# A change to a kernel

A Trainium2 kernel in raw Bass. Each change is traced through the code before it is run; then its result is given, and at the end why.

## The inputs

From the reference program:

~~~python
kernel_name = 'mk_flamingo_gated_d1_seqx_r4_56dd21'
~~~

The reference program's inputs, by name, type and shape:

~~~text
x: float32 [4, 512, 256]
ctx_768: float32 [4, 1601, 192]
g_xattn: float32 [1]
g_ffn: float32 [1]
L0_xattn_Wq: float32 [256, 256]
L0_xattn_bq: float32 [256]
L0_xattn_Wk: float32 [192, 256]
L0_xattn_bk: float32 [256]
L0_xattn_Wv: float32 [192, 256]
L0_xattn_bv: float32 [256]
L0_xattn_W1: float32 [256, 512]
L0_xattn_b1: float32 [512]
L0_xattn_W2: float32 [512, 256]
L0_xattn_b2: float32 [256]
L0_ffn_Wg_s: float32 [512, 256]
L0_ffn_Wu_s: float32 [512, 256]
L0_ffn_Wd_s: float32 [256, 512]
L0_ffn_Wg: float32 [8, 512, 256]
L0_ffn_Wu: float32 [8, 512, 256]
L0_ffn_Wd: float32 [8, 256, 512]
L0_ffn_Wr: float32 [8, 256]
L0_ffn_rb: float32 [8]
~~~

## The kernel

This version passes the check below. Parts that the changes do not touch are left out, as marked.

~~~python
from contextlib import ExitStack
import numpy as np
import concourse.bass as bass
from concourse import mybir
ALU = mybir.AluOpType
ACT = mybir.ActivationFunctionType
AX = mybir.AxisListType
F32 = mybir.dt.float32
F32R = mybir.dt.float32r
I32 = mybir.dt.int32
U32 = mybir.dt.uint32
P = 128
B, N, D = 4, 512, 256
M, C = 1601, 192
H, HD = 16, 16
F1 = 512
E = 8
DMA_RING = 4096
EPS = 1e-5
SCALE = HD ** -0.5
NT = N // P
TT = B * NT
# ... lines 23 to 28 stand in the diff
FK = F2 // P
TOP = 2
NBLK = (TOP * B * N - E) // P + E
NXB = 4
NYG = 4
STK = 3 * HD
# ... lines 35 to 53 stand in the diff
        for n, chunk in enumerate(chunks):
            at = start + n * MT // len(chunks)
            if at < 0:
                prologue.append(chunk)
            else:
                jobs[at].append(chunk)
        jobs[start + MT].append(("MX", u))
    for u in range(UNITS):
        b, hg = divmod(u, 4)
        extra = {}
# ... lines 64 to 83 stand in the diff
        def kept(name, shape):
            return whole.enter_context(nc.sbuf_tensor(name, shape, F32))
        x1 = kept("x1", [P, TT, D])
        stats, mv = kept("stats", [P, TT, 6]), kept("mv", [P, TT, 2])
        veps, power, rstd = kept("veps", [P, TT]), kept("power", [P, TT]), kept("rstd", [P, TT])
        tg = kept("tg", [P, 2])
        ident = kept("ident", [P, P])
        xg_dram = nc.dram_tensor("sorted_x", (NBLK * P, D), F32).ap()
        yg_dram = nc.dram_tensor("sorted_y", (NBLK * P, D), F32).ap()
        attention(nc, I, x1, stats, mv, veps, power, rstd, tg, ident, xg_dram)
        experts(nc, I, O, x1, stats, mv, veps, power, rstd, tg, ident, xg_dram, yg_dram)
def rstd_on_pool(nc, pool, tiles, mv, veps, rstd, power, ready, at, done, before):
    n = tiles.stop - tiles.start
    pool.wait_ge(ready, at)
    nc.gpsimd.tensor_scalar(veps[:, tiles], mv[:, tiles, 1], EPS, None, ALU.add).then_inc(done, 1)
    pool.wait_ge(done, before + 1)
    nc.gpsimd.tensor_tensor(rstd[:, tiles], veps[:, tiles], power[:, 0:n], ALU.pow).then_inc(done, 1)
def attention(nc, I, x1, stats, mv, veps, power, rstd, tg, ident, xg_dram):
    prologue, steps, epilogue = schedule()
    order = list(prologue)
    for _, _, jobs in steps:
        order += jobs
    order += epilogue
    slot_of = {job: n for n, job in enumerate(order)}
    leading = [job for job in order if job[0] in ("Q", "K")]
    def hi_count(job):
        return leading.index(job) + 1
    def count(job):
        return slot_of[job] + 1
    with ExitStack() as ctx:
        def sb(name, shape, dt=F32):
# ... lines 115 to 121 stand in the diff
        sel = sb("sel", [P, 4])
        wq = sb("wq", [P, 2, D])
        wk0, wk1 = sb("wk0", [P, D]), sb("wk1", [C - P, D])
# ... lines 125 to 131 stand in the diff
        xnT = sb("xnT", [P, 2, N])
        qc = sb("qc", [P, 2, 2, N], F32R)
        kc = sb("kc", [P, 2, 2, MP], F32R)
        vp = sb("vp", [P, 2, MT, H, VW])
        kst = [sb(f"kst{i}", [P, 2, MP], F32R) for i in range(NKB)]
        qst = [sb(f"qst{i}", [P, 4, N], F32R) for i in range(NKB)]
        zrow = sb("zrow", [4, P])
        zeros = sb("zeros", [P, D])
        mpart = sb("mpart", [P, 4, NT, 4])
        mx = sb("mx", [P, 4, NT])
        mneg = sb("mneg", [16, P], F32R)
        probs = sb("probs", [P, NPB, 4, N])
# ... lines 144 to 155 stand in the diff
        spread_ready = sem("spread_ready")
        hi_ready = sem("hi_ready")
        xn_ready = sem("xn_ready")
        ring_full, ring_free = sem("ring_full"), sem("ring_free")
        dve_part = sem("dve_part")
        stack_loaded = [sem(f"stack_loaded{i}") for i in range(NKB)]
        row_loaded = [sem(f"row_loaded{i}") for i in range(NKB)]
        mx_ready = sem("mx_ready")
        st_full, exp_done, pv_done, pv_free = sem("st_full"), sem("exp_done"), sem("pv_done"), sem("pv_free")
        x1_ready = sem("x1_ready")
        zeroed = sem("zeroed")
        STACK_LOADS = 16 * 4 * 7
        block = ctx.enter_context(nc.Block())
        @block.sync
        def _(sp):
            for b in range(B):
                sp.dma_start(x1[:, b * NT:(b + 1) * NT, :],
# ... lines 173 to 190 stand in the diff
                    for j in range(2):
                        head = 4 * hg + 2 * p + j
                        dt, r = head // 8, HD * (head % 8)
                        for g, (qpart, kpart) in enumerate(((0, 0), (0, 1), (1, 0))):
                            at = 64 * j + HD * g
                            sp.dma_start(kst[u % NKB][at:at + HD, p, :].bitcast(F32),
                                         kc[r:r + HD, dt, kpart, :].bitcast(F32)).then_inc(stack_loaded[u % NKB], 16)
                            sp.dma_start(qst[u % NKB][at:at + HD, 2 * p + j, :].bitcast(F32),
                                         qc[r:r + HD, dt, qpart, :].bitcast(F32)).then_inc(stack_loaded[u % NKB], 16)
                        at = 64 * j + STK
                        sp.dma_start(qst[u % NKB][at:at + 1, 2 * p + j, :].rearrange("o (t n) -> o t n", n=P).bitcast(F32),
                                     zrow[:]).then_inc(stack_loaded[u % NKB], 16)
            def load_rows(u):
                sp.wait_ge(ring_free, count(("MX", u)))
                for h in range(4):
# ... lines 206 to 212 stand in the diff
            load_stacks(1)
            load_rows(0)
            load_ctx(1)
            for u in range(UNITS):
# ... lines 217 to 226 stand in the diff
            nc.gpsimd.memset(power[:], -0.5)
            nc.gpsimd.memset(ident[:], 0.0).then_inc(pool_ready, 1)
            nc.gpsimd.memset(sel[:], 0.0).then_inc(pool_ready, 1)
            pool.wait_ge(pool_ready, 2)
            nc.gpsimd.affine_select(out=ident[:], in_=ident[:], compare_op=ALU.not_equal, fill=1.0, base=0,
# ... lines 232 to 238 stand in the diff
            for i in range(NKB):
                nc.gpsimd.memset(qst[i][:].bitcast(F32), 0.0)
                last = nc.gpsimd.memset(kst[i][:].bitcast(F32), 1.0)
            last.then_inc(pool_ready, 1)
            def make_rstd(b):
                rstd_on_pool(nc, pool, slice(b * NT, (b + 1) * NT), mv, veps, rstd, power, var_ready, b + 1,
                             rstd_ready, 2 * b)
            make_rstd(0)
            make_rstd(1)
            for u in range(UNITS):
                if u % 4 == 1 and u // 4 + 2 < B:
                    make_rstd(u // 4 + 2)
                pool.wait_ge(ring_free, count(("SUM", u)))
                nc.gpsimd.tensor_copy(rspread[:], rden[:, :, :, None].to_broadcast([P, NT, 4, 32])
                                      ).then_inc(spread_ready, 1)
        @block.scalar
        def _(act):
# ... lines 256 to 261 stand in the diff
                             (b1[:], I["b1"]),
                             (bv[:], I["bv"].partition_broadcast(P)),
                             (b2[:], I["b2"].partition_broadcast(P)),
# ... lines 265 to 271 stand in the diff
                if u > 0:
                    act.wait_ge(ring_free, count(("DIV", u - 1)))
                nc.scalar.activation(osb[:], pv_ps[:], ACT.Copy).then_inc(pv_free, 1)
            def take_hi(job):
# ... lines 276 to 293 stand in the diff
            for u in range(UNITS):
                for mt in range(MT):
                    w, m = key_rows(mt), MT * u + mt
                    for h in range(4):
                        act.wait_ge(st_full, 4 * m + h + 1)
                        if h == 0 and m >= NPB:
                            act.wait_ge(pv_done, m - NPB + 1)
                        nc.scalar.activation(probs[0:w, m % NPB, h, :], st_ps[0:w, (4 * m + h) % NST, :], ACT.Exp,
                                             scale=SCALE).then_inc(exp_done, 1)
                    if mt == 0 and u > 0:
                        take_pv(u - 1)
                    for job in steps[m][2]:
                        take_hi(job)
            take_pv(UNITS - 1)
        @block.tensor
# ... lines 309 to 383 stand in the diff
                if mt == 0 and h == 0:
                    pe.wait_ge(row_loaded[u % NKB], 64 * (u // NKB + 1))
                if idx >= NST:
                    pe.wait_ge(exp_done, idx - NST + 1)
                nc.tensor.matmul(st_ps[0:w, idx % NST, :], kst[u % NKB][:, h // 2, mt * P:mt * P + w],
                                 qst[u % NKB][:, h, :], start=True, stop=True).then_inc(st_full, 1)
            def pv(m):
                u, mt = divmod(m, MT)
                b, hg = divmod(u, 4)
# ... lines 393 to 424 stand in the diff
        def _(dve):
            parts = [0]
            def own(ins):
                parts[0] += 1
                ins.then_inc(dve_part, 1)
                dve.wait_ge(dve_part, parts[0])
            nc.vector.memset(pv_ps[:], 0.0).then_inc(pv_free, 1)
            def statistics(b):
                dve.wait_ge(x_loaded[b], 16)
                for i in range(b * NT, (b + 1) * NT):
                    last = nc.vector.bn_stats(stats[:, i, :], x1[:, i, :])
                own(last)
                for i in range(b * NT, (b + 1) * NT):
# ... lines 438 to 444 stand in the diff
                    i = b * NT + t
                    nc.vector.tensor_scalar(xn[:, t, :], x1[:, i, :], mv[:, i, 0:1], rstd[:, i:i + 1],
# ... lines 447 to 525 stand in the diff
                                                       ).then_inc(x1_ready, 1)
            for job in prologue:
                do(job)
            for u, mt, jobs in steps:
                for job in jobs:
                    do(job)
            for job in epilogue:
                do(job)
def experts(nc, I, O, x1, stats, mv, veps, power, rstd, tg, ident, xg_dram, yg_dram):
    with ExitStack() as ctx:
        def sb(name, shape, dt=F32):
            return ctx.enter_context(nc.sbuf_tensor(name, shape, dt))
        def sem(name):
            return ctx.enter_context(nc.semaphore(name))
        gu_ps = ctx.enter_context(nc.psum_tensor("gu_ps", [P, 2, 2, 512], F32))
        ht_ps = ctx.enter_context(nc.psum_tensor("ht_ps", [P, 2, 512], F32))
        y_ps = ctx.enter_context(nc.psum_tensor("y_ps", [P, 512], F32))
        t_ps = ctx.enter_context(nc.psum_tensor("t_ps", [P, 512], F32))
        xn2 = sb("xn2", [P, TT, D])
        xn2T = sb("xn2T", [P, 2, TT * P])
        acc = sb("acc", [P, TT, D])
        wgu_s, wd_s = sb("wgu_s", [P, 2, 2 * F2]), sb("wd_s", [P, FK, D])
        wgu = sb("wgu", [P, E, 2, 2 * F2])
        wd = sb("wd", [P, E, FK, D])
        wr, rb = sb("wr", [P, 2, E]), sb("rb", [P, E])
        lower, ones = sb("lower", [P, P]), sb("ones", [P, P])
        count_i, count_f = sb("count_i", [P, NBLK], I32), sb("count_f", [P, NBLK])
        thr = sb("thr", [P, TT])
        tri_i, tri = sb("tri_i", [P, E, E], I32), sb("tri", [P, E, E])
        logit = sb("logit", [P, TT, E])
        prob = sb("prob", [P, TT, E])
        top = sb("top", [P, TT, 8])
        top_i, top_f = sb("top_i", [P, TT, 8], U32), sb("top_f", [P, TT, 8])
        hot = sb("hot", [P, 2, TT, E])
        cnt = sb("cnt", [P, TT, E])
        pos = sb("pos", [P, TT, E])
        total, nblk, base = sb("total", [P, E]), sb("nblk", [P, E]), sb("base", [P, E])
        over = sb("over", [P, E, TT])
        below = sb("below", [P, E, E])
        past = sb("past", [P, NBLK, E])
        owner_f, owner = sb("owner_f", [P, NBLK]), sb("owner", [P, NBLK], I32)
        pick = sb("pick", [P, TT, E])
        slot_f, slot_i = sb("slot_f", [P, 2, TT]), sb("slot_i", [P, 2, TT], I32)
        s_sb, h_sb = sb("s_sb", [P, 2, F2]), sb("h_sb", [P, 2, F2])
        hT = sb("hT", [P, 2, FK, P])
        xb, xbT = sb("xb", [P, NXB, D]), sb("xbT", [P, 2, 2, P])
        ysb = sb("ysb", [P, NXB, D])
        yg = sb("y_back", [P, NYG, 2, D])
        w_s, w_e = sem("w_s"), [sem(f"w_e{e}") for e in range(E)]
        r_loaded = sem("r_loaded")
        consts = sem("consts")
        ln = sem("ln")
        sq = sem("sq")
        xn2_ready, turned, xn2T_ready = sem("xn2_ready"), sem("turned"), sem("xn2T_ready")
        logits_full, logits_ready, exp_ready = sem("logits_full"), sem("logits_ready"), sem("exp_ready")
        cnt_ready, rank_full, slots_ready = sem("cnt_ready"), sem("rank_full"), sem("slots_ready")
        step = sem("step")
        scattered = sem("scattered")
        gu_full, silu_done, h_ready = sem("gu_full"), sem("silu_done"), sem("h_ready")
        ht_full, ht_copied, y_full, y_out = sem("ht_full"), sem("ht_copied"), sem("y_full"), sem("y_out")
        t_full, xt_ready = sem("t_full"), sem("xt_ready")
        xb_loaded = [sem(f"xb_loaded{i}") for i in range(NXB)]
        y_stored = [sem(f"y_stored{i}") for i in range(NXB)]
        gathered = [sem(f"gathered{i}") for i in range(NYG)]
        combined, out_done = sem("combined"), sem("out_stored")
        JOBS = TT + NBLK
        block = ctx.enter_context(nc.Block())
        @block.sync
        def _(sp):
            sp.dma_start(wr[:], I["WrT"].rearrange("(k p) e -> p k e", p=P)).then_inc(r_loaded, 16)
            sp.dma_start(rb[:], I["rb"].partition_broadcast(P)).then_inc(r_loaded, 16)
            def load_expert(e, gu, down, done):
                for k in range(2):
                    rows = slice(k * P, (k + 1) * P)
                    sp.dma_start(gu[:, k, 0:F2], I["WgT"][e, rows, :]).then_inc(done, 16)
                    sp.dma_start(gu[:, k, F2:2 * F2], I["WuT"][e, rows, :]).then_inc(done, 16)
                sp.dma_start(down, I["WdT"][e].rearrange("(k p) n -> p k n", p=P)).then_inc(done, 16)
# ... lines 603 to 605 left out
            def load_block(r):
                if r >= NXB:
                    sp.wait_ge(t_full, r - NXB + 1)
                sp.dma_start(xb[:, r % NXB, :], xg_dram[r * P:(r + 1) * P, :]).then_inc(xb_loaded[r % NXB], 16)
            sp.wait_ge(scattered, 16 * 2 * TT)
            for r in range(NXB - 1):
                load_block(r)
            for r in range(NBLK):
                if r + NXB - 1 < NBLK:
                    load_block(r + NXB - 1)
                sp.wait_ge(y_out, TT + r + 1)
                sp.dma_start(yg_dram[r * P:(r + 1) * P, :], ysb[:, r % NXB, :]).then_inc(y_stored[r % NXB], 16)
            for t in range(TT):
                sp.wait_ge(combined, t + 1)
                sp.dma_start(O["out"][t // NT, (t % NT) * P:(t % NT + 1) * P, :], x1[:, t, :]).then_inc(out_done, 16)
            sp.wait_ge(out_done, 16 * TT)
        @block.gpsimd
        def _(pool):
# ... lines 624 to 629 left out
            rstd_on_pool(nc, pool, slice(0, TT), mv, veps, rstd, power, ln, 1, sq, 0)
# ... lines 631 to 646 left out
        def _(act):
# ... lines 648 to 666 left out
        def _(pe):
            owners = {}
            for g in range(TT // 4):
# ... lines 670 to 672 left out
                for k in range(2):
                    for t in range(4):
                        last = nc.tensor.transpose(gu_ps[:, g % 2, k, t * P:(t + 1) * P],
                                                   xn2[:, 4 * g + t, k * P:(k + 1) * P], ident[:])
# ... lines 677 to 684 left out
            def ranks():
# ... lines 686 to 688 left out
                at, n = TT * E, TT * E
                nc.tensor.matmul(t_ps[:, at:at + E], lower[:], flat[:, 0:E], start=True, stop=True)
                nc.tensor.matmul(t_ps[:, at + E:at + n], lower[:], flat[:, E:n], start=True, stop=False)
                for s in range(TT - 1, 0, -1):
                    nc.tensor.matmul(t_ps[:, at + s * E:at + n], ones[:], flat[:, 0:n - s * E],
                                     start=False, stop=(s == 1))
                for t in range(TT):
                    last = nc.tensor.matmul(t_ps[:, at + n:at + n + E], ones[:], cnt[:, t, :],
                                            start=(t == 0), stop=(t == TT - 1))
                last.then_inc(rank_full, 1)
            def turn_block(r):
# ... lines 700 to 702 left out
                for k in range(2):
                    last = nc.tensor.transpose(t_ps[:, k * P:(k + 1) * P], xb[:, r % NXB, k * P:(k + 1) * P], ident[:])
# ... lines 705 to 726 left out
            def turn_hidden(i):
# ... lines 728 to 730 left out
                for k in range(FK):
                    last = nc.tensor.transpose(ht_ps[:, i % 2, k * P:(k + 1) * P], h_sb[:, i % 2, k * P:(k + 1) * P],
                                               ident[:])
                last.then_inc(ht_full, 1)
            def down(i):
# ... lines 736 to 739 left out
                for k in range(FK):
                    w = wd_s[:, k, :] if r < 0 else wd[:, bass.ds(owners[r], 1), k, :]
                    last = nc.tensor.matmul(y_ps[:, 0:D], hT[:, i % 2, k, :], w, start=(k == 0), stop=(k == FK - 1))
# ... lines 743 to 755 left out
        def _(dve):
# ... lines 757 to 768 left out
            for t in range(TT):
                nc.vector.tensor_scalar(xn2[:, t, :], x1[:, t, :], mv[:, t, 0:1], rstd[:, t:t + 1],
                                        ALU.subtract, ALU.mult).then_inc(xn2_ready, 1)
# ... lines 772 to 776 left out
            nc.vector.tensor_scalar(thr[:], count_f[:, 0:TT], float(P), None, ALU.mult)
# ... lines 778 to 780 left out
            nc.vector.tensor_tensor(logit[:], t_ps[:, 0:TT * E].rearrange("p (t e) -> p t e", e=E),
                                    rb[:, None, :].to_broadcast([P, TT, E]), ALU.add).then_inc(logits_ready, 1)
            dve.wait_ge(exp_ready, 1)
            own(nc.vector.tensor_scalar(logit[:], prob[:], 1.0, None, ALU.add))
            own(nc.vector.reciprocal(prob[:], logit[:]))
# ... lines 786 to 796 left out
            nc.vector.tensor_tensor(cnt[:], hot[:, 0], hot[:, 1], ALU.add).then_inc(cnt_ready, 1)
            def make_slots():
# ... lines 799 to 802 left out
                own(nc.vector.tensor_reduce(nblk[:], over[:], AX.X, ALU.add))
                own(nc.vector.tensor_tensor(below[:], tri[:], nblk[:, None, :].to_broadcast([P, E, E]), ALU.mult))
                own(nc.vector.tensor_reduce(base[:], below[:], AX.X, ALU.add))
                own(nc.vector.tensor_tensor(past[:, :, 0:E - 1], count_f[:, :, None].to_broadcast([P, NBLK, E - 1]),
                                            base[:, None, 1:E].to_broadcast([P, NBLK, E - 1]), ALU.is_ge))
                own(nc.vector.tensor_reduce(owner_f[:], past[:, :, 0:E - 1], AX.X, ALU.add))
                own(nc.vector.tensor_copy(owner[:], owner_f[:]))
                own(nc.vector.tensor_scalar(base[:], base[:], float(P), None, ALU.mult))
                own(nc.vector.tensor_tensor(pos[:], t_ps[:, TT * E:2 * TT * E].rearrange("p (t e) -> p t e", e=E),
                                            base[:, None, :].to_broadcast([P, TT, E]), ALU.add))
                for c in range(2):
                    own(nc.vector.tensor_tensor(pick[:], hot[:, c], pos[:], ALU.mult))
                    own(nc.vector.tensor_reduce(slot_f[:, c], pick[:], AX.X, ALU.add))
                nc.vector.tensor_copy(slot_i[:], slot_f[:]).then_inc(slots_ready, 1)
            def hidden(i):
# ... lines 818 to 820 left out
                nc.vector.tensor_tensor(h_sb[:, i % 2, :], s_sb[:, i % 2, :], gu_ps[:, i % 2, 1, :],
                                        ALU.mult).then_inc(h_ready, 1)
# ... lines 823 to 827 left out
            def take_y(i):
# ... lines 829 to 836 left out
                nc.vector.tensor_copy(dst, y_ps[:, 0:D]).then_inc(y_out, 1)
# ... lines 838 to 847 left out
            for t in range(TT):
                dve.wait_ge(gathered[t % NYG], 32 * (t // NYG + 1))
                for c in range(2):
                    own(nc.vector.scalar_tensor_tensor(out=acc[:, t, :], in0=yg[:, t % NYG, c, :],
                                                       scalar=top[:, t, c:c + 1], in1=acc[:, t, :],
                                                       op0=ALU.mult, op1=ALU.add))
                nc.vector.scalar_tensor_tensor(out=x1[:, t, :], in0=acc[:, t, :], scalar=tg[:, 1:2],
                                               in1=x1[:, t, :], op0=ALU.mult, op1=ALU.add).then_inc(combined, 1)
def score_at(q):
    return q * SCH if q < 3 else MP - SCH
# ... lines 858 to 861 left out
_INS = {
    "x": ("x", None), "g_xattn": ("g_xattn", None), "g_ffn": ("g_ffn", None),
    "Wq": ("L0_xattn_Wq", None), "bq": ("L0_xattn_bq", "columns"),
    "Wk": ("L0_xattn_Wk", None), "bk": ("L0_xattn_bk", "columns"),
    "Wv": ("L0_xattn_Wv", None), "bv": ("L0_xattn_bv", None),
    "W1": ("L0_xattn_W1", None), "b1": ("L0_xattn_b1", "columns"),
    "W2": ("L0_xattn_W2", None), "b2": ("L0_xattn_b2", None),
# ... lines 869 to 873 left out
def kernel(**inputs):
# ... lines 875 to 878 left out
    for name, (source, turned) in _INS.items():
# ... lines 880 to 886 left out
        aps[name] = nc.dram_tensor(f"in_{name}", a.shape, mybir.dt.from_np(a.dtype), kind="ExternalInput").ap()
    out = nc.dram_tensor("out_0", (B, N, D), F32, kind="ExternalOutput").ap()
# ... lines 889 to 891 left out
~~~

## The check

Each version is built for the chip and then run in the instruction-level simulator with its race detector on. The run must end, and the outputs must be finite and agree with the reference within bounds. A version can fail by a data race, a semaphore race, a deadlock, NaN or inf, wrong values, a read of memory that it has not written, or a refusal by the build. The simulator fills memory that was never written with NaN and refuses most reads of bytes that still belong to an earlier tile.

## Change 1, to the kernel above

~~~diff
--- before.py
+++ after.py
@@ -23,6 +23,7 @@
 MT = (M + P - 1) // P
 MP = 1604
 KCH = MP // 4
+VJOBS = (MT + 1) // 2
 SCH = 402
 UNITS = B * H // 4
 F2 = 512
@@ -35,19 +36,20 @@
 NKB = 3
 NPB = 2
 LEAD = 2
+NSLOT = 4
 NST = 3
 VW = HD + 1
 def key_rows(mt):
     return min(P, M - mt * P)
 def schedule():
     def proj(b):
-        return ([("XT", b), ("Q", b)] + [("K", b, dt, half) for dt in range(2) for half in range(2)],
-                [("V", b, g) for g in range((MT + 3) // 4)])
+        return ([("XT", b, dt) for dt in range(2)] + [("Q", b, dt) for dt in range(2)],
+                [("K", b, dt, q) for dt in range(2) for q in range(4)],
+                [("V", b, g) for g in range(VJOBS)])
     def scores(u):
-        return [("S", u, p, t, q) for p in range(2) for t in range(NT) for q in range(4)]
-    qk, v = proj(0)
-    first = scores(0)
-    prologue = qk + v + first + [("MX", 0)]
+        return [("S", u, h, t, q) for h in range(4) for t in range(NT) for q in range(4)]
+    qj, k, v = proj(0)
+    prologue = qj + k + v + scores(0) + [("MX", 0)]
     jobs = [[] for _ in range(UNITS * MT)]
     for u in range(1, UNITS):
         chunks, start = scores(u), MT * (u - 1) - LEAD
@@ -64,20 +66,26 @@
         if u > 0:
             extra[1], extra[2] = [("SUM", u - 1)], [("DIV", u - 1)]
         if hg == 0 and b > 0:
-            extra[5], extra[7] = [("W1", b - 1, 0)], [("W1", b - 1, 1)]
-            extra[9] = [("W2", b - 1)]
+            for f in range(F1 // P):
+                extra[5 + f] = [("W1", b - 1, f)]
+            extra[10], extra[11] = [("W2", b - 1, 0)], [("W2", b - 1, 1)]
         if b + 1 < B:
-            qk, v = proj(b + 1)
+            qj, k, v = proj(b + 1)
             if hg == 1:
-                extra[4], extra[6], extra[8], extra[10] = [qk[0]], [qk[1]], [qk[2]], [qk[3]]
+                extra[3], extra[5], extra[6] = qj[0:2], qj[2:3], qj[3:4]
+                for n in range(5):
+                    extra[8 + n] = k[n:n + 1]
             if hg == 2:
-                extra[0], extra[3] = [qk[4]], [qk[5]]
-                extra[5], extra[7], extra[9], extra[12] = [v[0]], [v[1]], [v[2]], [v[3]]
+                extra[0] = k[5:6]
+                extra[1], extra[3] = extra[1] + k[6:7], k[7:8]
+                for n in range(VJOBS):
+                    extra[4 + n] = v[n:n + 1]
         for mt, more in extra.items():
             jobs[MT * u + mt] += more
     steps = [(m // MT, m % MT, sorted(jobs[m], key=lambda job: job[0] != "S")) for m in range(UNITS * MT)]
     b = B - 1
-    epilogue = [("SUM", UNITS - 1), ("DIV", UNITS - 1), ("W1", b, 0), ("W1", b, 1), ("W2", b)]
+    epilogue = ([("SUM", UNITS - 1), ("DIV", UNITS - 1)] + [("W1", b, f) for f in range(F1 // P)] +
+                [("W2", b, 0), ("W2", b, 1)])
     return prologue, steps, epilogue
 def build(nc, I, O):
     with ExitStack() as whole:
@@ -115,7 +123,7 @@
             return ctx.enter_context(nc.sbuf_tensor(name, shape, dt))
         def sem(name):
             return ctx.enter_context(nc.semaphore(name))
-        ring = ctx.enter_context(nc.psum_tensor("ring", [P, 2, 2, 512], F32))
+        ring = ctx.enter_context(nc.psum_tensor("ring", [P, NSLOT, 512], F32))
         st_ps = ctx.enter_context(nc.psum_tensor("st_ps", [P, NST, 512], F32))
         pv_ps = ctx.enter_context(nc.psum_tensor("pv_ps", [P, 512], F32))
         gates = sb("gates", [P, 2])
@@ -125,7 +133,7 @@
         wv0, wv1 = sb("wv0", [P, D]), sb("wv1", [C - P, D])
         bq, bk, b1 = sb("bq", [P, 2]), sb("bk", [P, 2]), sb("b1", [P, F1 // P])
         bv, b2 = sb("bv", [P, D]), sb("b2", [P, D])
-        w1p = sb("w1p", [P, 4, F1])
+        w1 = sb("w1", [P, 2, F1])
         w2 = sb("w2", [P, F1 // P, D])
         c0, c1 = sb("c0", [P, MP]), sb("c1", [C - P, MP])
         xn = sb("xn", [P, NT, D])
@@ -144,12 +152,13 @@
         osb = sb("osb", [P, N])
         rden = sb("rden", [P, NT, 4])
         rspread = sb("rspread", [P, NT, 4, 32])
-        on = sb("on", [P, 4, N])
+        on = sb("on", [P, 2, N])
+        onc = sb("onc", [P, 2, N])
         h1 = sb("h1", [P, F1 // P, N])
-        ytmp = h1[:, 0:2, :].rearrange("p a (c d) -> p (a c) d", d=D)
+        ytmp = sb("ytmp", [P, NT, D])
         x_loaded, w_loaded = [sem(f"x_loaded{b}") for b in range(B)], sem("w_loaded")
         ctx_loaded = sem("ctx_loaded")
-        w1_loaded = sem("w1_loaded")
+        packed = sem("packed")
         pool_ready = sem("pool_ready")
         var_ready, rstd_ready = sem("var_ready"), sem("rstd_ready")
         tanh_done = sem("tanh_done")
@@ -173,18 +182,22 @@
                              I["x"][b].rearrange("(t p) d -> p t d", p=P)).then_inc(x_loaded[b], 16)
             def load_ctx(b):
                 if b > 0:
-                    sp.wait_ge(ring_full, count(("V", b - 1, 3)))
+                    sp.wait_ge(ring_full, count(("V", b - 1, VJOBS - 1)))
                 for dst, r0, r1 in ((c0, 0, P), (c1, P, C)):
                     sp.dma_start(dst[:, 0:M], I["ctxT"][b, r0:r1, :]).then_inc(ctx_loaded, 16)
                     sp.dma_start(dst[:, M:MP], I["ctxT"][b, r0:r1, 2 * M - MP:M]).then_inc(ctx_loaded, 16)
             load_ctx(0)
-            sp.wait_ge(pool_ready, 5)
-            for h in range(4):
-                sp.dma_start(w1p[32 * h:32 * h + HD, :, :],
-                             I["W1"].rearrange("(g h d) n -> h d g n", g=4, h=4)[h]).then_inc(w1_loaded, 16)
+            def pack(u):
+                sp.wait_ge(ring_free, count(("DIV", u)))
+                b, hg = divmod(u, 4)
+                if hg == 0 and b > 0:
+                    sp.wait_ge(ring_full, count(("W1", b - 1, F1 // P - 1)))
+                for h in range(4):
+                    at = 64 * (hg % 2) + HD * h
+                    sp.dma_start(onc[at:at + HD, hg // 2, :], on[32 * h:32 * h + HD, u % 2, :]).then_inc(packed, 16)
             def load_stacks(u):
                 b, hg = divmod(u, 4)
-                sp.wait_ge(ring_free, count(("K", b, 1, 1)))
+                sp.wait_ge(ring_free, count(("K", b, 1, 3)))
                 if u >= NKB:
                     sp.wait_ge(st_full, 4 * MT * (u - NKB + 1))
                 for p in range(2):
@@ -206,7 +219,7 @@
                     at = 64 * (h % 2) + STK
                     sp.dma_start(qst[u % NKB][at:at + 1, h, :].rearrange("o (t n) -> o t n", n=P).bitcast(F32),
                                  mneg[NT * h:NT * (h + 1), :].bitcast(F32)).then_inc(row_loaded[u % NKB], 16)
-            sp.wait_ge(pool_ready, 6)
+            sp.wait_ge(pool_ready, 5)
             sp.dma_start(xg_dram.rearrange("(j p) d -> p j d", p=P),
                          zeros[:, None, :].to_broadcast([P, NBLK, D])).then_inc(zeroed, 16)
             load_stacks(0)
@@ -217,10 +230,13 @@
                 b, hg = divmod(u, 4)
                 if u + 2 < UNITS:
                     load_stacks(u + 2)
+                if u > 0:
+                    pack(u - 1)
                 if u + 1 < UNITS:
                     load_rows(u + 1)
                 if hg == 2 and b + 2 < B:
                     load_ctx(b + 2)
+            pack(UNITS - 1)
             sp.wait_ge(zeroed, 16)
         @block.gpsimd
         def _(pool):
@@ -232,7 +248,6 @@
                                     pattern=[[-1, P]], channel_multiplier=1).then_inc(pool_ready, 1)
             nc.gpsimd.affine_select(out=sel[:], in_=sel[:], compare_op=ALU.not_equal, fill=1.0, base=-HD,
                                     pattern=[[-32, 4]], channel_multiplier=1).then_inc(pool_ready, 1)
-            nc.gpsimd.memset(w1p[:], 0.0).then_inc(pool_ready, 1)
             nc.gpsimd.memset(zrow[:], 0.0)
             nc.gpsimd.memset(zeros[:], 0.0)
             nc.gpsimd.memset(vp[:, :, :, :, HD:VW].rearrange("p c m h o -> p (c m h) o"), 1.0)
@@ -256,6 +271,7 @@
             for dst, src in ((wq[:], I["Wq"].rearrange("(k p) n -> p k n", p=P)),
                              (wk0[:], I["Wk"][0:P, :]), (wk1[:], I["Wk"][P:C, :]),
                              (wv0[:], I["Wv"][0:P, :]), (wv1[:], I["Wv"][P:C, :]),
+                             (w1[:], I["W1"].rearrange("(k p) n -> p k n", p=P)),
                              (w2[:], I["W2"].rearrange("(k p) n -> p k n", p=P)),
                              (bq[:], I["bq"]),
                              (bk[:], I["bk"]),
@@ -265,7 +281,7 @@
                              (gates[:, 0:1], I["g_xattn"].partition_broadcast(P)),
                              (gates[:, 1:2], I["g_ffn"].partition_broadcast(P))):
                 act.dma_start(dst, src).then_inc(w_loaded, 16)
-            act.wait_ge(w_loaded, 16 * 13)
+            act.wait_ge(w_loaded, 16 * 14)
             nc.scalar.activation(tg[:], gates[:], ACT.Tanh).then_inc(tanh_done, 1)
             def take_pv(u):
                 act.wait_ge(pv_done, MT * (u + 1))
@@ -276,18 +292,18 @@
                 if job[0] not in ("Q", "K"):
                     return
                 b = job[1]
-                if job[0] == "Q" and b > 0:
+                dt = job[2]
+                if job[0] == "Q" and dt == 0 and b > 0:
                     u = 4 * b - 1
                     act.wait_ge(stack_loaded[u % NKB], STACK_LOADS * (u // NKB + 1))
                 act.wait_ge(ring_full, count(job))
-                slot = ring[:, slot_of[job] % 2]
+                slot = ring[:, slot_of[job] % NSLOT]
                 if job[0] == "Q":
-                    for dt in range(2):
-                        last = nc.scalar.activation(qc[:, dt, 0, :], slot[:, dt, :], ACT.Identity, bias=bq[:, dt:dt + 1])
+                    last = nc.scalar.activation(qc[:, dt, 0, :], slot, ACT.Identity, bias=bq[:, dt:dt + 1])
                 else:
-                    dt, half = job[2:]
-                    hi = kc[:, dt, 0, 2 * half * KCH:(2 * half + 2) * KCH].rearrange("p (i n) -> p i n", i=2)
-                    last = nc.scalar.activation(hi, slot[:, :, 0:KCH], ACT.Identity, bias=bk[:, dt:dt + 1])
+                    q = job[3]
+                    last = nc.scalar.activation(kc[:, dt, 0, q * KCH:(q + 1) * KCH], slot[:, 0:KCH], ACT.Identity,
+                                                bias=bk[:, dt:dt + 1])
                 last.then_inc(hi_ready, 1)
             for job in prologue:
                 take_hi(job)
@@ -309,75 +325,69 @@
         def _(pe):
             def do(job):
                 n = slot_of[job]
-                slot = ring[:, n % 2]
-                if n >= 2:
-                    pe.wait_ge(ring_free, n - 1)
+                slot = ring[:, n % NSLOT]
+                if n >= NSLOT:
+                    pe.wait_ge(ring_free, n - NSLOT + 1)
                 kind = job[0]
                 if kind == "XT":
-                    pe.wait_ge(xn_ready, NT * (job[1] + 1))
-                    for dt in range(2):
-                        for t in range(NT):
-                            last = nc.tensor.transpose(slot[:, dt, t * P:(t + 1) * P],
-                                                       xn[:, t, dt * P:(dt + 1) * P], ident[:])
+                    _, b, dt = job
+                    pe.wait_ge(xn_ready, NT * (b + 1))
+                    for t in range(NT):
+                        last = nc.tensor.transpose(slot[:, t * P:(t + 1) * P], xn[:, t, dt * P:(dt + 1) * P], ident[:])
                 elif kind == "Q":
-                    pe.wait_ge(ring_free, n)
-                    for dt in range(2):
-                        for k in range(2):
-                            last = nc.tensor.matmul(slot[:, dt, :], wq[:, k, dt * P:(dt + 1) * P], xnT[:, k, :],
-                                                    start=(k == 0), stop=(k == 1))
+                    _, b, dt = job
+                    pe.wait_ge(ring_free, count(("XT", b, 1)))
+                    for k in range(2):
+                        last = nc.tensor.matmul(slot, wq[:, k, dt * P:(dt + 1) * P], xnT[:, k, :],
+                                                start=(k == 0), stop=(k == 1))
                 elif kind == "K":
-                    _, b, dt, half = job
+                    _, b, dt, q = job
                     pe.wait_ge(ctx_loaded, 64 * (b + 1))
-                    for i in range(2):
-                        at = (2 * half + i) * KCH
-                        for k, (w, c) in enumerate(((wk0, c0), (wk1, c1))):
-                            last = nc.tensor.matmul(slot[:, i, 0:KCH], w[:, dt * P:(dt + 1) * P], c[:, at:at + KCH],
-                                                    start=(k == 0), stop=(k == 1))
+                    for k, (w, c) in enumerate(((wk0, c0), (wk1, c1))):
+                        last = nc.tensor.matmul(slot[:, 0:KCH], w[:, dt * P:(dt + 1) * P],
+                                                c[:, q * KCH:(q + 1) * KCH], start=(k == 0), stop=(k == 1))
                 elif kind == "V":
                     _, b, g = job
-                    for mt in range(4 * g, min(4 * g + 4, MT)):
-                        w, i = key_rows(mt), mt % 4
+                    for mt in range(2 * g, min(2 * g + 2, MT)):
+                        w, i = key_rows(mt), mt % 2
                         for k, (c, wv) in enumerate(((c0, wv0), (c1, wv1))):
-                            last = nc.tensor.matmul(slot[0:w, i // 2, (i % 2) * D:(i % 2 + 1) * D],
-                                                    c[:, mt * P:mt * P + w], wv[:, :],
+                            last = nc.tensor.matmul(slot[0:w, i * D:(i + 1) * D], c[:, mt * P:mt * P + w], wv[:, :],
                                                     start=(k == 0), stop=(k == 1))
                 elif kind == "S":
-                    _, u, p, t, q = job
-                    if (p, t, q) == (0, 0, 0):
+                    _, u, h, t, q = job
+                    if (h, t, q) == (0, 0, 0):
                         pe.wait_ge(stack_loaded[u % NKB], STACK_LOADS * (u // NKB + 1))
-                    for j in range(2):
-                        last = nc.tensor.matmul(slot[:, j, 0:SCH], qst[u % NKB][:, 2 * p + j, t * P:(t + 1) * P],
-                                                kst[u % NKB][:, p, score_at(q):score_at(q) + SCH],
-                                                start=True, stop=True)
+                    last = nc.tensor.matmul(slot[:, 0:SCH], qst[u % NKB][:, h, t * P:(t + 1) * P],
+                                            kst[u % NKB][:, h // 2, score_at(q):score_at(q) + SCH],
+                                            start=True, stop=True)
                 elif kind == "MX":
                     pe.wait_ge(mx_ready, job[1] + 1)
-                    last = nc.tensor.transpose(slot[0:16, 0, 0:P], mx[:].rearrange("p h t -> p (h t)"), ident[:])
+                    last = nc.tensor.transpose(slot[0:16, 0:P], mx[:].rearrange("p h t -> p (h t)"), ident[:])
                 elif kind == "SUM":
                     pe.wait_ge(pv_free, job[1] + 2)
                     for t in range(NT):
-                        last = nc.tensor.matmul(slot[:, 0, 4 * t:4 * t + 4], osb[:, t * P:(t + 1) * P],
+                        last = nc.tensor.matmul(slot[:, 4 * t:4 * t + 4], osb[:, t * P:(t + 1) * P],
                                                 sel[:], start=True, stop=True)
                 elif kind == "DIV":
                     pe.wait_ge(spread_ready, job[1] + 1)
                     for t in range(NT):
-                        last = nc.tensor.matmul(slot[:, 0, t * P:(t + 1) * P],
+                        last = nc.tensor.matmul(slot[:, t * P:(t + 1) * P],
                                                 rspread[:, t].rearrange("p h j -> p (h j)"),
                                                 ident[:], start=True, stop=True)
                 elif kind == "W1":
+                    _, b, f = job
+                    pe.wait_ge(packed, 64 * 4 * (b + 1))
+                    for k in range(2):
+                        last = nc.tensor.matmul(slot, w1[:, k, f * P:(f + 1) * P], onc[:, k, :],
+                                                start=(k == 0), stop=(k == 1))
+                elif kind == "W2":
                     _, b, half = job
-                    pe.wait_ge(ring_free, count(("DIV", 4 * b + 3)))
+                    pe.wait_ge(ring_free, count(("W1", b, F1 // P - 1)))
                     for i in range(2):
-                        f = 2 * half + i
-                        for k in range(4):
-                            last = nc.tensor.matmul(slot[:, i, :], w1p[:, k, f * P:(f + 1) * P], on[:, k, :],
-                                                    start=(k == 0), stop=(k == 3))
-                elif kind == "W2":
-                    pe.wait_ge(ring_free, count(("W1", job[1], 1)))
-                    for t in range(NT):
+                        t = 2 * half + i
                         for k in range(F1 // P):
-                            last = nc.tensor.matmul(slot[:, t // 2, (t % 2) * D:(t % 2 + 1) * D],
-                                                    h1[:, k, t * P:(t + 1) * P], w2[:, k, :],
-                                                    start=(k == 0), stop=(k == F1 // P - 1))
+                            last = nc.tensor.matmul(slot[:, i * D:(i + 1) * D], h1[:, k, t * P:(t + 1) * P],
+                                                    w2[:, k, :], start=(k == 0), stop=(k == F1 // P - 1))
                 last.then_inc(ring_full, 1)
             def st(u, mt, h):
                 w, idx = key_rows(mt), 4 * (MT * u + mt) + h
@@ -393,32 +403,30 @@
                 w = key_rows(mt)
                 pe.wait_ge(exp_done, 4 * (m + 1))
                 if mt == 0:
-                    pe.wait_ge(ring_free, count(("V", b, 3)))
+                    pe.wait_ge(ring_free, count(("V", b, VJOBS - 1)))
                     pe.wait_ge(pv_free, u + 1)
                 for h in range(4):
                     last = nc.tensor.matmul(pv_ps[32 * h:32 * h + VW, :], vp[0:w, b % 2, mt, 4 * hg + h, :],
                                             probs[0:w, m % NPB, h, :], start=(mt == 0), stop=(mt == MT - 1))
                 last.then_inc(pv_done, 1)
             pe.wait_ge(pool_ready, 4)
-            pe.wait_ge(w_loaded, 16 * 13)
+            pe.wait_ge(w_loaded, 16 * 14)
             for job in prologue:
                 do(job)
             for u, mt, jobs in steps:
                 chunks = [job for job in jobs if job[0] == "S"]
                 others = [job for job in jobs if job[0] != "S"]
                 for h in range(4):
-                    if h % 2 == 0:
-                        for job in chunks[h // 2:h // 2 + 1]:
-                            do(job)
+                    for job in chunks[h:h + 1]:
+                        do(job)
                     st(u, mt, h)
-                for job in chunks[2:]:
+                for job in chunks[4:]:
                     do(job)
                 if MT * u + mt > 0:
                     pv(MT * u + mt - 1)
                 for job in others:
                     do(job)
             pv(MT * UNITS - 1)
-            pe.wait_ge(w1_loaded, 64)
             for job in epilogue:
                 do(job)
         @block.vector
@@ -438,7 +446,7 @@
                     last = nc.vector.bn_aggr(mv[:, i, :], stats[:, i, :])
                 last.then_inc(var_ready, 1)
             statistics(0)
-            dve.wait_ge(w_loaded, 16 * 13)
+            dve.wait_ge(w_loaded, 16 * 14)
             def normalise(b):
                 dve.wait_ge(rstd_ready, 2 * b + 2)
                 for t in range(NT):
@@ -447,79 +455,74 @@
                                             ALU.subtract, ALU.mult).then_inc(xn_ready, 1)
             def do(job):
                 n = slot_of[job]
-                slot = ring[:, n % 2]
+                slot = ring[:, n % NSLOT]
                 kind = job[0]
-                if kind == "XT":
+                if kind == "XT" and job[2] == 0:
                     normalise(job[1])
-                if kind == "XT" and job[1] + 1 < B:
-                    statistics(job[1] + 1)
+                    if job[1] + 1 < B:
+                        statistics(job[1] + 1)
                 dve.wait_ge(ring_full, n + 1)
                 if kind == "XT":
-                    nc.vector.tensor_copy(xnT[:], slot).then_inc(ring_free, 1)
+                    nc.vector.tensor_copy(xnT[:, job[2], :], slot).then_inc(ring_free, 1)
                 elif kind == "Q":
-                    b = job[1]
+                    _, b, dt = job
                     dve.wait_ge(hi_ready, hi_count(job))
-                    for dt in range(2):
-                        last = nc.vector.scalar_tensor_tensor(out=qc[:, dt, 1, :], in0=slot[:, dt, :],
-                                                              scalar=bq[:, dt:dt + 1],
-                                                              in1=qc[:, dt, 0, :].bitcast(F32),
-                                                              op0=ALU.add, op1=ALU.subtract)
-                    last.then_inc(ring_free, 1)
+                    nc.vector.scalar_tensor_tensor(out=qc[:, dt, 1, :], in0=slot, scalar=bq[:, dt:dt + 1],
+                                                   in1=qc[:, dt, 0, :].bitcast(F32), op0=ALU.add, op1=ALU.subtract
+                                                   ).then_inc(ring_free, 1)
                 elif kind == "K":
-                    _, b, dt, half = job
-                    cols = slice(2 * half * KCH, (2 * half + 2) * KCH)
-                    hi = kc[:, dt, 0, cols].rearrange("p (i n) -> p i n", i=2)
-                    lo = kc[:, dt, 1, cols].rearrange("p (i n) -> p i n", i=2)
+                    _, b, dt, q = job
+                    cols = slice(q * KCH, (q + 1) * KCH)
                     dve.wait_ge(hi_ready, hi_count(job))
-                    last = nc.vector.scalar_tensor_tensor(out=lo, in0=slot[:, :, 0:KCH], scalar=bk[:, dt:dt + 1],
-                                                          in1=hi.bitcast(F32), op0=ALU.add, op1=ALU.subtract)
-                    last.then_inc(ring_free, 1)
+                    nc.vector.scalar_tensor_tensor(out=kc[:, dt, 1, cols], in0=slot[:, 0:KCH], scalar=bk[:, dt:dt + 1],
+                                                   in1=kc[:, dt, 0, cols].bitcast(F32), op0=ALU.add, op1=ALU.subtract
+                                                   ).then_inc(ring_free, 1)
                 elif kind == "V":
                     _, b, g = job
-                    mts = min(4, MT - 4 * g)
-                    w = key_rows(4 * g + mts - 1)
+                    mts = min(2, MT - 2 * g)
+                    w = key_rows(2 * g + mts - 1)
                     if b >= 2 and g == 0:
                         dve.wait_ge(pv_done, 4 * MT * (b - 1))
                     for i in range(mts):
                         last = nc.vector.tensor_tensor(
-                            vp[0:w, b % 2, 4 * g + i, :, 0:HD],
-                            slot[0:w, i // 2, (i % 2) * D:(i % 2 + 1) * D].rearrange("p (h d) -> p h d", d=HD),
+                            vp[0:w, b % 2, 2 * g + i, :, 0:HD],
+                            slot[0:w, i * D:(i + 1) * D].rearrange("p (h d) -> p h d", d=HD),
                             bv[0:w].rearrange("p (h d) -> p h d", d=HD), ALU.add)
                     last.then_inc(ring_free, 1)
                 elif kind == "S":
-                    _, u, p, t, q = job
-                    if (p, t, q) == (0, 0, 0) and u >= 1:
+                    _, u, h, t, q = job
+                    if (h, t, q) == (0, 0, 0) and u >= 1:
                         dve.wait_ge(mx_ready, u)
-                    last = nc.vector.tensor_reduce(mpart[:, 2 * p:2 * p + 2, t, q], slot[:, :, 0:SCH], AX.X, ALU.max)
+                    last = nc.vector.tensor_reduce(mpart[:, h, t, q:q + 1], slot[:, 0:SCH], AX.X, ALU.max)
                     last.then_inc(ring_free, 1)
-                    if (p, t, q) == (1, NT - 1, 3):
+                    if (h, t, q) == (3, NT - 1, 3):
                         dve.wait_ge(ring_free, n + 1)
                         nc.vector.tensor_reduce(mx[:], mpart[:], AX.X, ALU.max).then_inc(mx_ready, 1)
                 elif kind == "MX":
                     u = job[1]
                     if u >= 1:
                         dve.wait_ge(row_loaded[(u - 1) % NKB], 64 * ((u - 1) // NKB + 1))
-                    nc.vector.tensor_scalar(mneg[:], slot[0:16, 0, 0:P], -1.0, None, ALU.mult).then_inc(ring_free, 1)
+                    nc.vector.tensor_scalar(mneg[:], slot[0:16, 0:P], -1.0, None, ALU.mult).then_inc(ring_free, 1)
                 elif kind == "SUM":
-                    nc.vector.reciprocal(rden[:].rearrange("p t h -> p (t h)"), slot[:, 0, 0:16]).then_inc(ring_free, 1)
+                    nc.vector.reciprocal(rden[:].rearrange("p t h -> p (t h)"), slot[:, 0:16]).then_inc(ring_free, 1)
                 elif kind == "DIV":
-                    nc.vector.tensor_tensor(on[:, job[1] % 4, :], osb[:], slot[:, 0, :], ALU.mult).then_inc(ring_free, 1)
+                    u = job[1]
+                    if u >= 2:
+                        dve.wait_ge(packed, 64 * (u - 1))
+                    nc.vector.tensor_tensor(on[:, u % 2, :], osb[:], slot, ALU.mult).then_inc(ring_free, 1)
                 elif kind == "W1":
+                    f = job[2]
+                    nc.vector.tensor_scalar(h1[:, f, :], slot, b1[:, f:f + 1], 0.0, ALU.add, ALU.max
+                                            ).then_inc(ring_free, 1)
+                elif kind == "W2":
                     _, b, half = job
                     for i in range(2):
-                        f = 2 * half + i
-                        last = nc.vector.tensor_scalar(h1[:, f, :], slot[:, i, :], b1[:, f:f + 1], 0.0,
-                                                       ALU.add, ALU.max)
-                    last.then_inc(ring_free, 1)
-                elif kind == "W2":
-                    b = job[1]
-                    for t in range(NT):
-                        last = nc.vector.tensor_tensor(ytmp[:, t, :], slot[:, t // 2, (t % 2) * D:(t % 2 + 1) * D],
-                                                       b2[:], ALU.add)
+                        last = nc.vector.tensor_tensor(ytmp[:, 2 * half + i, :], slot[:, i * D:(i + 1) * D], b2[:],
+                                                       ALU.add)
                     last.then_inc(ring_free, 1)
                     dve.wait_ge(ring_free, n + 1)
                     dve.wait_ge(tanh_done, 1)
-                    for t in range(NT):
+                    for t in range(2 * half, 2 * half + 2):
                         i = b * NT + t
                         nc.vector.scalar_tensor_tensor(out=x1[:, i, :], in0=ytmp[:, t, :], scalar=tg[:, 0:1],
                                                        in1=x1[:, i, :], op0=ALU.mult, op1=ALU.add
~~~

### Trace

1. Hunks in order.
- Constants: `VJOBS` = (13+1)//2 = 7 and `NSLOT` = 4.
- `schedule()`: XT and Q per dt, K per quarter, V per two key tiles, S per head, W1 per f, W2 per half; new step positions.
- PSUM `ring` becomes `[P, NSLOT, 512]`.
- `w1p` becomes `w1`; `on` shrinks to two slots; `onc` is new; `ytmp` gets its own bytes.
- Semaphore `w1_loaded` goes and `packed` comes.
- Sync: `pack(u)` is new, and the waits on V, K and `pool_ready` change.
- Pool: one memset goes. Scalar: a fourteenth weight load, and `take_hi` per bank.
- Tensor and Vector: jobs use one bank each, and DIV waits on `packed`.

2. Space. `ring` was 2·2 banks and is 4 banks; with `st_ps` 3 and `pv_ps` 1 the total stays 8. In SBUF, per partition: `w1p` 8192 to `w1` 4096; `on` 8192 to 4096 plus `onc` 4096; `ytmp` adds 4096. The net is 0 bytes.

3. Does `pool_ready` still add up? The increments are ident memset 1, sel memset 2, two selects 3 and 4, then `last` 5. Sync waits for 5, and Tensor and its identity users wait for 4. The removed `w1p` memset goes together with the removed wait. `w_loaded` has 14 loads and all three waits ask for 16·14.

4. Do the schedule positions collide? For hg 1: XT at mt 3, Q at 5 and 6, K0–K4 at 8–12. For hg 2: K5 at 0, K6 appended at 1 after SUM, K7 at 3, V0–V6 at 4–10. For hg 0: W1 at 5–8, W2 at 10 and 11. SUM and DIV stay at 1 and 2. No entry is overwritten, and mt never exceeds 12. S has 64 chunks over 13 steps, at most 5 per step. Tensor issues `chunks[h:h+1]` for four heads, then `chunks[4:]`, which keeps the `slot_of` order.

5. Ring reuse. Job n uses bank n%4 and waits `ring_free` ≥ n−3, so job n−4 has been consumed. Job 4 waits for 1. Each Vector job branch increments once, both W2 halves included. Scalar reads a Q or K bank before Vector does, since Vector waits `hi_ready`; those two reads of one bank do not overlap. Tensor overwrites only after Vector's increment. No bank conflict arises.

6. Is `xnT` complete before Q? Q waits `count(("XT", b, 1))`, and Vector's increments cover both halves. The next XT copy is behind a `ring_full` wait that comes after the older Q. `normalise` and `statistics` run only for dt 0, once per batch.

7. K quarters cover 0–401, 401–802, 802–1203, 1203–1604. Stacks wait for (K, b, 1, 3), the last K. For V, g=6 has mts=1 and w=65, writing tile 12; the others have w=128. Two groups share a bank one after the other; the second start clears bits but not data, as the Trainium skill's PSUM page says, and the first group is already finished. `c0`/`c1` are reloaded after V6, and all K jobs precede V0.

8. S: `mpart[:, h, t, q:q+1]` receives one value; h, t, q cover 4·4·4. The final reduce waits `ring_free` n+1. For the next unit `mx_ready` ≥ u guards `mpart`. `mx` is rewritten only after the MX job's `ring_full`.

9. Is `onc` fully and correctly written? Rows 64·(hg%2)+16h for 16 rows, k = hg//2: hg=0 gives 0–63 of k 0, hg=1 gives 64–127, hg=2 and 3 the same in k 1. Feature 64hg+16h+d equals 128k+row, matching `w1`'s `(k p)`. W1 of batch b waits `packed` 256(b+1). Pack 4b+4 waits for the last W1 of b, so no later increment can fill this count. `onc` is not overwritten early.

10. Deadlock? Iteration u of Sync does stacks u+2 (st of units below u), pack u−1 (DIV at unit u, mt 2), rows u+1 (MX at unit u, mt 11), then context (V6 at mt 10). W1 of b−1 at unit 4b, mt 5 needs pack 4b−1, which is issued after mt 2 of that unit. Everything awaited lies earlier in step order, so no cycle appears.

11. `on` reuse: DIV u writes `on[:, u % 2, :]`, last read by pack u−2. The guard is `dve.wait_ge(packed, 64 * (u - 1))`, meant to say packs 0..u−2 have finished. Which increments can supply it? Take u=2: the threshold is 64, and pack 0 gives 64 through four loads of 16. Pack 1 waits only for `ring_free` at DIV 1, which Vector has passed well before DIV 2. DIV 1 has no `packed` wait (u<2). Thus pack 1's four DMAs can be outstanding with pack 0's on the same semaphore. For instance 48 from pack 0 and 16 from pack 1 make 64.

12. Does something else make pack 0 finish before pack 1 is issued? Sync between them waits for MX 2 (in `load_rows(2)`), K, `st_full` and DIV 1; none depends on `packed`. The first Tensor wait on `packed` is W1 of batch 0, at unit 4. Both packs are issued from Sync, but the Trainium skill's DMA page says completion is not FIFO per issuing engine, and warns that two in-flight DMAs sharing one semaphore let a wait pass early. So the count does not identify pack 0.

13. A middle trip, u=6: the threshold is 320 for packs 0–4. Pack 5 waits DIV 5, which asked for 256, packs 0–3. Pack 4 and pack 5 again may be outstanding together. At u=15 the threshold is 896, with pack 13 and pack 14 in the same position. By contrast `stack_loaded` and `row_loaded` are split over NKB semaphores, and `ctx_loaded` is consumed before its next load.

14. Remaining places. `h1` is rewritten only after W2's `ring_full`. W2 half 0 and 1 write `ytmp` tiles 0–1 and 2–3 and wait `ring_free` n+1 before reading. `qc` is overwritten after `stack_loaded` of unit 4b−1, and unit 4b−2's load was waited by its first S, ahead of Q. Values otherwise follow the old arithmetic.

15. Weighing. Space, ring, values and progress all close. The one open item is the Vector wait on `packed` at DIV 2 and later: increments of pack u−1 can meet a wait meant for pack u−2. In simulated time pack u−2 should be long finished, so values would be right; a detector that judges by ordering should report it as a semaphore race, first at u=2. The same hole would leave the write of `on` unordered with pack u−2's read. The forecast is a semaphore race, with a pass possible if the detector only follows actual arrival.

Verdict before the run: it fails with a semaphore race (chance of passing: 30 in 100).

### Result

The version failed with a semaphore race.

~~~text
SemaphoreRace: DVE (I-10904) waits for semaphore $106 packed >= 832, which can be met by SP (I-688) (incremented it to 784), SP (I-689) (incremented it to 800), SP (I-690) (incremented it to 816), SP (I-691) (incremented it to 832) and also by SP (I-698) (incremented it to 848), SP (I-699) (incremented it to 864), SP (I-700) (incremented it to 880), SP (I-701) (incremented it to 896): on hardware the wait may pass after either.
~~~

## Trying a fix

Steps 11 to 13 found this fault. The wait `packed >= 832` is 64·13, so DIV 14: I-688 to I-691 (784 to 832) are pack 12, and I-698 to I-701 (848 to 896) are pack 13. The message names u=14 rather than u=2.

~~~diff
--- before.py
+++ after.py
@@ -159,5 +159,5 @@
         x_loaded, w_loaded = [sem(f"x_loaded{b}") for b in range(B)], sem("w_loaded")
         ctx_loaded = sem("ctx_loaded")
-        packed = sem("packed")
+        packed = [sem(f"packed{i}") for i in range(2)]
         pool_ready = sem("pool_ready")
         var_ready, rstd_ready = sem("var_ready"), sem("rstd_ready")
@@ -195,5 +195,5 @@
                 for h in range(4):
                     at = 64 * (hg % 2) + HD * h
-                    sp.dma_start(onc[at:at + HD, hg // 2, :], on[32 * h:32 * h + HD, u % 2, :]).then_inc(packed, 16)
+                    sp.dma_start(onc[at:at + HD, hg // 2, :], on[32 * h:32 * h + HD, u % 2, :]).then_inc(packed[u % 2], 16)
             def load_stacks(u):
                 b, hg = divmod(u, 4)
@@ -377,5 +377,6 @@
                 elif kind == "W1":
                     _, b, f = job
-                    pe.wait_ge(packed, 64 * 4 * (b + 1))
+                    for i in range(2):
+                        pe.wait_ge(packed[i], 64 * 2 * (b + 1))
                     for k in range(2):
                         last = nc.tensor.matmul(slot, w1[:, k, f * P:(f + 1) * P], onc[:, k, :],
@@ -509,5 +510,5 @@
                     u = job[1]
                     if u >= 2:
-                        dve.wait_ge(packed, 64 * (u - 1))
+                        dve.wait_ge(packed[u % 2], 64 * (u // 2))
                     nc.vector.tensor_tensor(on[:, u % 2, :], osb[:], slot, ALU.mult).then_inc(ring_free, 1)
                 elif kind == "W1":
~~~

Each slot of `on` has its own count. DIV u waits for the u//2 earlier packs of its parity, and pack u, the next to increment it, follows DIV u. W1 of batch b needs two packs per parity and batch, hence 128(b+1) on each; pack 4b+4 and everything behind it follow that W1. One semaphore is added and no bytes. The remaining risk is a second fault that the first one hid. Chance of passing: 88 in 100.

The patched version passed the check.

The run confirms the split count by slot parity, with W1's waits changed alongside; no hunk was run alone. The patched version was not run on a chip. It cures the fault: the wait of DIV u on `packed[u % 2]` can be filled only by its slot's earlier packs. One more semaphore is used and W1 waits on two counts; no overlap is given up. The printed lines show no other place to mend.

## Why change 1 failed

An increment that a wait for at least a count does not count can race with it only when it is ordered neither after the wait nor after the increments that the wait counts. Pack 13's increments are ordered after neither for the wait of DIV 14, as the message reports, and the Trainium skill's DMA page warns of this for DMAs in flight on one semaphore. Before the change no DMA read `on`: Tensor's W1 matmuls did, and Vector's wait on their `ring_full` came before the next batch's DIV rewrote a slot.

A chip could be harmed: the DMA page says that completion is not FIFO per issuing engine, and reports stale data observed with a shared semaphore. Damage in this kernel is not run.

The trace in hindsight. The forecast was right. Step 11 decided it, and step 12 looked for another order between the two packs and found none.

Step 15 is false in "first at u=2" and in "DIV 2 and later": the reported wait belongs to u = 14. Up to u = 13 the first S of unit u+2 waits for `load_stacks(u + 2)`, which Sync issues after pack u−2, and Vector consumes that S before DIV u. Those loads include DMAs of 16 partitions, as the packs are, so on each of the 16 engines their strongly ordered increments land after pack u−2's, and pack u−2 is done before DIV u. For u = 14 and 15 there is no such load. This fits the report of u = 14; that the detector follows this order is inferred.

So step 11's example of 48 and 16 is not a state that DIV 2's wait can meet, and step 15's unordered write of `on` is left only at u = 14 and 15. Step 12 looked only at what comes before pack 1 is issued, and so missed the stack load that follows pack 0 and is awaited before DIV 2. Step 13's thresholds 320 and 896 recount correctly; of its two cases u = 6 is covered by a stack load and u = 15 is not.

On step 15's doubt, the message names increments that "can" meet the wait, so the detector judges by more than which increments met it in the run. The pass of the patched version bears out the cause. No step rested on left-out lines.

To carry over. For each wait for at least a count, list the increments that it does not count, and check that each is ordered after the wait or after the increments that it counts. Where neither holds, the count may not identify what has landed: look for another wait that already covers it, or split the semaphore.
